# A change to a kernel

A Trainium2 kernel in raw Bass. Each change is traced through the code before it is run; then its result is given, and at the end why.

## The inputs

The reference program's inputs, by name, type and shape:

~~~text
x: float32 [4, 512, 512]
ctx_1024: float32 [4, 512, 256]
g_xattn: float32 [1]
g_ffn: float32 [1]
L0_xattn_in_proj_w: float32 [512, 256]
L0_xattn_conv_w: float32 [512, 4]
L0_xattn_conv_b: float32 [512]
L0_xattn_x_proj_w: float32 [48, 512]
L0_xattn_dt_proj_w: float32 [512, 16]
L0_xattn_dt_proj_b: float32 [512]
L0_xattn_A_log: float32 [512, 16]
L0_xattn_D: float32 [512]
L0_ffn_w_ln1: float32 [512]
L0_ffn_wq: float32 [512, 512]
L0_ffn_bq: float32 [512]
L0_ffn_wk: float32 [512, 512]
L0_ffn_bk: float32 [512]
L0_ffn_wv: float32 [512, 512]
L0_ffn_bv: float32 [512]
L0_ffn_wo: float32 [512, 512]
L0_ffn_w_ln2: float32 [512]
L0_ffn_w_router: float32 [512, 8]
L0_ffn_w_gate_e: float32 [8, 512, 352]
L0_ffn_w_up_e: float32 [8, 512, 352]
L0_ffn_w_down_e: float32 [8, 352, 512]
L0_ffn_w_sh_gate: float32 [512, 1408]
L0_ffn_w_sh_up: float32 [512, 1408]
L0_ffn_w_sh_down: float32 [1408, 512]
L0_ffn_w_sh_eg: float32 [512, 1]
~~~

## The kernel

This version passes the check below. Parts that the changes do not touch are left out, as marked.

~~~python
import numpy as np
from contextlib import ExitStack
import concourse.bass as bass
from concourse import mybir
B, L, H = 4, 512, 512
DC = 256
DI, NS, DR = 512, 16, 16
TAPS = 4
NH, HD = 16, 32
NE, EI = 8, 352
NU = 12
P = 128
T4 = L // P
KC = H // P
HB = 2
TH = HB * T4
CW = [128, 128, 96]
# ... lines 18 to 23 left out
def build(nc, x_in, ctx_in, gates_in, w_in_in, chan_in, xproj_in, dtproj_in, watt_in, bqk_in,
# ... lines 25 to 29 left out
    ds = bass.ds
    SCALE = float(HD) ** -0.5
    ctx = ExitStack()
    with ctx:
        def sem(name):
            return ctx.enter_context(nc.semaphore(name))
# ... lines 36 to 40 left out
        xs = keep("xs", [P, B * T4, H])
        ident = keep("ident", [P, P])
# ... lines 43 to 45 left out
        chan = keep("chan", [P, T4, TAPS + 3 + NS])
# ... lines 47 to 64 left out
        wah = mid("wah", [P, KC, 4 * H], f32r)
# ... lines 66 to 68 left out
        wraw = scn("wraw", [P, 4 * H])
# ... lines 70 to 74 left out
        DL = scn("DL", [P, T4, L])
        DU = scn("DU", [P, T4, L])
        ZS = scn("ZS", [P, T4, L])
        YA = scn("YA", [P, T4, L])
        HS = scn("HS", [P, 2, T4, L])
        GB = scn("GB", [P, 2, T4, L])
        T2, T1 = HS[:, 0], HS[:, 1]
        U2 = GB[:, 0]
        xd = scn("xd", [DR + 2 * NS, L])
        Ct = scn("Ct", [P, T4, NS])
# ... lines 85 to 106 left out
        EX = att("EX", [P, 2, 2, L])
        PT = att("PT", [P, 2, 2, L])
        QB, RC, RS = EX[:, 0], EX[:, 1], PT[:, 0]
        wagain = [t[:].rearrange("p a b l -> p (a b l)") for t in (EX, PT)]
# ... lines 111 to 118 left out
        abn = att("abn", [P, T4, 6])
        amv = att("amv", [P, T4, 2])
# ... lines 121 to 156 left out
        A23 = pb("A23", [P, 2, L])
        A45 = pb("A45", [P, 2, L])
        A67 = pb("A67", [P, 2, L])
        bank = [t[:, k, :] for t in (A01, A23, A45, A67) for k in range(2)]
        Q = bank[0:4]
        DA = bank[4:6]
        HT = bank[6:8]
        SB = [A01, A23]
        PB = A45
        CX, WK = bank[6], bank[7]
        FG, FU, FD = bank[0:2], bank[2:4], bank[4:6]
        EB = bank[6:8]
# ... lines 169 to 172 left out
        const_in = sem("const_in")
        x_in_s = [sem(f"x_loaded{h}") for h in range(2)]
        ctx_in_s = [sem(f"ctx_loaded{h}") for h in range(2)]
        consts = sem("consts")
        scanw_in = [sem(f"scan_weights_loaded{h}") for h in range(2)]
        ddiag_s = sem("ddiag_made")
        rows_made = sem("rows_of_constants_made")
        z_bn, z_mv, z_norm, z_n, z_t, z_done = [sem("z_" + n) for n in
                                                ("stats", "meanvar", "norm", "normed", "tanh", "done")]
        xp_mm, cv_init, cv_tap, u_t, u_done = [sem(n) for n in
                                               ("inproj_ready", "conv_started", "conv_tap", "u_tanh", "u_done")]
        xd_mm, xd_ready, b_stored = sem("xdbl_product"), sem("xdbl_ready"), sem("b_stored")
        bb_in = [sem("b_rows_loaded0"), sem("b_rows_loaded1")]
        ct_mm, ct_ready = sem("c_transposed"), sem("c_ready")
        dt_mm, dt_abs, dt_rel, dt_e, dt_l, dl_done, du_done = [sem("delta_" + n) for n in
                                                               ("product", "abs", "relu", "exp", "log", "done", "times_u")]
        yi_mm, yi_done, zT_ready = sem("du_term_product"), sem("y_started"), sem("z_transposed")
        dA_ready, gb_ready, scan_done = sem("decay_ready"), sem("input_ready"), sem("scan_done")
        hT_ready, y_acc, y_z, x1_done = sem("states_transposed"), sem("y_added"), sem("y_gated"), sem("x1_done")
        wraw_in, wah_done, wal_done = sem("att_weights_loaded"), sem("att_weights_hi"), sem("att_weights_lo")
        attc_in = [sem(f"att_consts_loaded{h}") for h in range(2)]
        rt_split = sem("router_split")
        a_bn, a_mv, a_norm, a_xl, a_hp = [sem("att_" + n) for n in ("stats", "meanvar", "norm", "normed", "scaled")]
        h1_mm, h1_hi, h1_lo = sem("h1_transposed"), sem("h1_hi"), sem("h1_lo")
        v_mm, v_done = sem("v_product"), sem("v_ready")
        qk_mm, qb_ready, rot_mm, rope_c, rope_s, qk_done = [sem(n) for n in
                                                            ("qk_product", "qk_biased", "qk_rotated", "rope_cos", "rope_sin", "qk_ready")]
        s_mm, mx_done, ex_done = sem("scores_ready"), sem("row_max"), sem("probs_ready")
        t_mm, pt_a, pt_b, pv_mm = sem("probs_transposed"), sem("probs_copied_even"), sem("probs_copied_odd"), sem("pv_ready")
        ri_done, p_done, cth_done, ctl_done = [sem(n) for n in
                                               ("row_sum_inverse", "probs_normed", "context_hi", "context_lo")]
        wo_mm, xm_done, xacc_done, sq_done, r2_s, hp2_done = [sem(n) for n in
                                                              ("wo_product", "residual_done", "residual_summed", "square_sum", "rms2", "h2_scaled")]
        h2_mm, hw_done, h2h_done, h2l_done, h2h_kept, h2l_kept, rt_mm, lg_done = [
            sem(n) for n in ("h2_transposed", "h2_weighted", "h2_hi", "h2_lo", "h2_hi_kept", "h2_lo_kept",
                             "router_product", "logits_ready")]
        gt, gt_e, gt_t, att_done = sem("gating_step"), sem("gating_exp"), sem("gating_tanh"), sem("attention_done")
        wg_in, wd_in = sem("gate_up_loaded"), sem("down_loaded")
        wgh_s, wgl_s, wdh_s, wdl_s = sem("gate_up_hi"), sem("gate_up_lo"), sem("down_hi"), sem("down_lo")
        gu_mm, f_t, f_p, f_a, f_ah, f_al = [sem(n) for n in
# ... lines 213 to 218 stand in the diff
        C_G4 = 8
        C4 = 4
        C_X1 = 4
        C_BST = 16
        C_ZT = 1
        C_SC = 8
        C_HT = 8
        C_YA = 4
        C_GB = 4
# ... lines 228 to 231 left out
        NL = 4
        GT = 11 + 4 * TH
        block = ctx.enter_context(nc.Block())
        def beside(unit, before, step, after):
            def run(e, prepare=None):
                for g in range(HB, B):
# ... lines 238 to 242 left out
                    with e.Fori(0, UN - last) as i:
# ... lines 244 to 250 left out
        def column(i, j):
            n = i * (SU // T4) + j // T4
            return slice(n, n + 1) if isinstance(n, int) else ds(n, 1)
        def wait_apart(e, what, value):
            e.wait_ge(const_in, 96)
            e.wait_ge(what, value)
# ... lines 257 to 270 left out
        def _(sp):
# ... lines 272 to 310 left out
            def expert_stage(half):
# ... lines 312 to 321 left out
                else:
# ... lines 323 to 327 left out
                    for g in range(HB, B):
# ... lines 329 to 331 left out
                        sp.wait_ge(xd_ready, g + 1)
                        sp.dma_start(b_scratch[g], exd[DR:DR + NS, :]).then_inc(b_stored, 16)
                        sp.wait_ge(b_stored, 16 * g + 16 + C_BST)
                        with sp.Fori(0, UN) as i:
                            unit(i + (UQ * (g - HB) + UP))
                            for n in range(SU // T4):
                                sp.wait_ge(gb4, T4 * NS * (g - HB) + SU * i + T4 * (n - 2) + T4 + C_G4)
                                sp.dma_start(eBB[:, n % 2, :], b_scratch[g, ds(4 * i + n, 1), :]
                                             .partition_broadcast(P)).then_inc(bb_in[n % 2], 16)
                experts_ended(sp, half)
                sp.dma_start(out[half], xs[:, half * TH:(half + 1) * TH, :]).then_inc(stored, 16)
# ... lines 343 to 348 left out
        def _(pe):
            pe.sem_inc(hT_ready, C_HT)
# ... lines 351 to 355 left out
            def split_product(out_, parts, rhs_parts, n):
                for k in range(n):
                    for j, (a, b) in enumerate(((0, 0), (0, 1), (1, 0))):
                        mm = nc.tensor.matmul(out_, parts[a](k), rhs_parts[b](k),
                                              start=(k == 0 and j == 0), stop=(k == n - 1 and j == 2))
                return mm
            def scan_stage(half):
# ... lines 363 to 365 left out
                    pe.wait_ge(const_in, 96)
                pe.wait_ge(ddiag_s, T4 * (half + 1))
                with pe.Fori(HB * half, HB * half + HB) as g:
                    for et in range(T4):
                        pe.wait_ge(x1_done, T4 * g + et + 1 - T4 + C_X1)
                        for k in range(DC // P):
                            mm = nc.tensor.matmul(Q[et], w_in[:, k, et * P:(et + 1) * P],
# ... lines 373 to 395 stand in the diff
                                                  U2[:, et, tt * P:(tt + 1) * P], ddiag[:, et, :],
                                                  start=True, stop=True)
                        mm.then_inc(yi_mm, 1)
                    pe.wait_ge(z_done, g + 1)
                    for tt in range(T4):
                        pe.wait_ge(yi_done, T4 * g + tt + 1)
                        for rt in range(T4):
                            mm = nc.tensor.transpose(Q[tt][:, rt * P:(rt + 1) * P],
                                                     ZS[:, rt, tt * P:(tt + 1) * P], ident[:])
                        mm.then_inc(zT_ready, 1)
                    with pe.Fori(0, NS // NL) as i:
                        for n in range(NL):
                            step = NS * g + NL * i + n
                            pe.wait_ge(scan_done, T4 * step + T4 + C_SC)
                            for tt in range(T4):
                                pe.wait_ge(y_acc, T4 * step + tt - 1 + C_YA)
                                for et in range(T4):
                                    mm = nc.tensor.transpose(HT[tt % 2][:, et * P:(et + 1) * P],
                                                             HS[:, n % 2, et, tt * P:(tt + 1) * P], ident[:])
                                mm.then_inc(hT_ready, 1)
            def attention_stage(half):
                scan_ended(pe, half)
# ... lines 418 to 425 stand in the diff
                    for k in range(KC):
                        mm = nc.tensor.transpose(bank[k][:, tt * P:(tt + 1) * P],
                                                 hp[:, tt, k * P:(k + 1) * P], ident[:])
                    if tt == T4 - 1:
# ... lines 430 to 435 stand in the diff
                    pe.wait_ge(h1_lo, KC * g + KC)
                    for tt in range(T4):
                        split_product(bank[tt],
                                      [lambda k, w=w: w[:, k, tt * P:(tt + 1) * P] for w in (h1h, h1l)],
                                      [lambda k, w=w: w[:, k, 2 * H:3 * H] for w in (wah, wal)], KC
                                      ).then_inc(v_mm, 1)
                    def product(m):
                        pe.wait_ge(qb_ready, 8 * g + m - 1 + C2)
                        split_product(bank[4 + m % 2],
                                      [lambda k, w=w: w[:, k, m * P:(m + 1) * P] for w in (wah, wal)],
# ... lines 446 to 457 left out
                    def scores(u, a):
                        i, hpair = divmod(u, NH // 2)
                        W = P * (i + 1)
# ... lines 461 to 469 left out
                        mm = nc.tensor.matmul(SB[u % 2][:, a, W - P:W], identb[:], maskb[:],
                                              start=False, stop=True)
                        if a:
                            mm.then_inc(s_mm, 1)
                    def turn(u):
# ... lines 475 to 478 left out
                        for a in range(2):
                            for kb in range(i + 1):
                                mm = nc.tensor.transpose(PB[:, a, kb * P:(kb + 1) * P],
                                                         EX[:, u % 2, a, kb * P:(kb + 1) * P], ident[:])
                        mm.then_inc(t_mm, 1)
                    def weigh(u, a):
# ... lines 485 to 491 left out
                        for kb in range(i + 1):
                            mm = nc.tensor.matmul(CX[r:r + HD, m * P:(m + 1) * P],
# ... lines 494 to 498 left out
                    def finish(i, step):
# ... lines 500 to 507 left out
                        if step == 1:
                            pe.wait_ge(hp2_done, t + 1)
                            for k in range(KC):
                                mm = nc.tensor.transpose(WK[:, k * P:(k + 1) * P],
# ... lines 512 to 540 left out
            def expert_stage(half):
# ... lines 542 to 568 left out
                def before(g, j):
# ... lines 570 to 585 left out
                    if j == 13:
                        wait_apart(pe, xd_ready, g + 1)
                        n3 = DR + 2 * NS
                        for tt in range(T4):
                            mm = nc.tensor.transpose(EB[1][:, tt * n3:(tt + 1) * n3],
# ... lines 591 to 601 left out
                    if j in (26, 27, 28, 29):
# ... lines 603 to 608 left out
                        for et in range(T4):
                            mm = nc.tensor.matmul(EB[tt % 2][:, et * P:(et + 1) * P],
# ... lines 611 to 613 left out
                def step(g, i, j):
# ... lines 615 to 617 left out
                    for tt in range(T4):
                        mm = nc.tensor.transpose(EB[1][:, tt * P:(tt + 1) * P],
                                                 eHS[:, j % 2, tt * P:(tt + 1) * P], ident[:])
                    mm.then_inc(hT_ready, 1)
                def after(g):
                    for tt in range(T4):
                        if tt == 0:
                            pe.wait_ge(scan_done, T4 * NS * (g + 1) + C_SC)
# ... lines 626 to 628 left out
                        for rt in range(T4):
                            mm = nc.tensor.transpose(EB[tt % 2][:, rt * P:(rt + 1) * P],
                                                     eZS[:, rt, tt * P:(tt + 1) * P], ident[:])
                        mm.then_inc(zT_ready, 1)
                if half:
                    with pe.Fori(NU, 2 * NU) as k:
# ... lines 635 to 645 left out
        def _(act):
# ... lines 647 to 649 left out
            def make_consts():
                act.wait_ge(const_in, 96)
                nc.scalar.activation(identb[:], ident[:], ACT.Copy).then_inc(consts, 1)
                nc.scalar.activation(maskb[:], mask[:], ACT.Copy).then_inc(consts, 1)
                nc.scalar.activation(tg[:, 0:2], gates[:], ACT.Tanh).then_inc(consts, 1)
                nc.scalar.activation(aneg[:], chan[:, :, TAPS + 3:], ACT.Exp).then_inc(consts, 1)
                act.wait_ge(consts, 4)
                nc.scalar.activation(aneg[:], aneg[:], ACT.Copy, scale=-1.0).then_inc(consts, 1)
                nc.scalar.activation(tg[:, 2:4], tg[:, 0:2], ACT.Copy, scale=0.5).then_inc(consts, 1)
                nc.scalar.activation(tgq[:], tg[:, 1:2], ACT.Copy, scale=0.25).then_inc(consts, 1)
                act.wait_ge(consts, 7)
            def scan_stage(half):
                if half:
# ... lines 663 to 710 stand in the diff
                            for et in range(T4):
                                act.wait_ge(scan_done, T4 * step + et - 1 + C_SC)
                                nc.scalar.activation(DA[et % 2], DL[:, et, :], ACT.Exp,
                                                     scale=aneg[:, et, ds(NL * i + n, 1)]).then_inc(dA_ready, 1)
            def attention_stage(half):
# ... lines 716 to 725 stand in the diff
                        act.wait_ge(xacc_done, T4 * (g - 1) + tt + 1)
                        act.wait_ge(h2_mm, T4 * (g - 1) + tt + 1)
                    nc.scalar.activation(XL[:, tt, :], xs[:, T4 * g + tt, :], ACT.Identity,
                                         bias=ast[:, 2, tt:tt + 1], scale=ast[:, 1, tt:tt + 1]
                                         ).then_inc(a_xl, 1)
                    act.wait_ge(a_xl, T4 * g + tt + 1)
                    nc.scalar.activation(hp[:, tt, :], XL[:, tt, :], ACT.Copy,
# ... lines 733 to 738 stand in the diff
                    act.wait_ge(h1_mm, g + 1)
                    for k in range(KC):
                        nc.scalar.activation(h1h[:, k, :], bank[k], ACT.Copy, scale=wln[:, 0, k:k + 1]
                                             ).then_inc(h1_hi, 1)
                    for m in range(8):
                        act.wait_ge(qk_mm, 8 * g + m + 1)
                        act.wait_ge(rot_mm, 8 * g + m - 1 + C2)
                        act.wait_ge(rope_c, 8 * g + m - 1 + C2)
                        nc.scalar.activation(QB[:, m % 2, :], bank[4 + m % 2], ACT.Identity,
                                             bias=bqk[:, m:m + 1]).then_inc(qb_ready, 1)
                    def probs(u):
                        i, hpair = divmod(u, NH // 2)
                        W = P * (i + 1)
                        act.wait_ge(mx_done, U0 + u + 1)
                        act.wait_ge(t_mm, U0 + u - 1 + C2)
                        for a in range(2):
                            ins = nc.scalar.activation(EX[:, u % 2, a, 0:W], SB[u % 2][:, a, 0:W], ACT.Exp,
                                                       bias=nm[:, u % 2, a:a + 1],
                                                       accum_out=rs[:, u % 2, a:a + 1])
                        ins.then_inc(ex_done, 1)
                    def copy_even(u):
                        W = P * (u // (NH // 2) + 1)
                        act.wait_ge(t_mm, U0 + u + 1 + C2)
                        act.wait_ge(pv_mm, U0 + u - 1 + C2)
                        nc.scalar.activation(PT[:, u % 2, 0, 0:W], PB[:, 0, 0:W], ACT.Copy).then_inc(pt_a, 1)
                    def finish(i, step):
                        t = T4 * g + i
                        if step == 0:
                            act.wait_ge(pv_mm, U0 + 8 * i + 8 + C2)
                            nc.scalar.activation(cth[:], CX.rearrange("p (k t) -> p k t", k=KC), ACT.Copy
# ... lines 769 to 773 left out
                        if step == 2:
                            act.wait_ge(r2_s, 3 * t + 3)
                            nc.scalar.activation(hp[:, i, :], XL[:, i, :], ACT.Copy,
                                                 scale=r2[:, 1, i:i + 1]).then_inc(hp2_done, 1)
                        if step == 3:
                            act.wait_ge(hw_done, t + 1)
                            nc.scalar.activation(cth[:], hw[:], ACT.Copy).then_inc(h2h_done, 1)
                            nc.scalar.activation(h2h[:, :, ds((g - HB * half) * L + i * P, P)], hw[:], ACT.Copy
# ... lines 782 to 797 left out
            def expert_stage(half):
# ... lines 799 to 808 left out
                def unit(k, place=lambda j: None, more=True):
                    S0 = NG * NCH * k
                    def tanh(s):
                        act.wait_ge(gu_mm, S0 + s + 1 + C1)
                        act.wait_ge(f_p, S0 + s - 1 + C2)
                        nc.scalar.activation(ft[0:CW[s % NCH], s % 2, :], FG[s % 2][0:CW[s % NCH], :], ACT.Tanh,
                                             scale=0.5).then_inc(f_t, 1)
# ... lines 816 to 835 left out
                    for c in range(KC):
                        if more:
                            split(k + 1, c)
                        if c < KC - 1:
                            place(2 * NG * NCH + 1 + c)
                def before(g, j):
                    if j in (2, 4, 6, 8):
                        et = j // 2 - 1
                        act.wait_ge(xp_mm, T4 * g + et + 1)
                        nc.scalar.activation(eDL[:, et, :], EB[et % 2], ACT.Identity,
                                             bias=chan[:, et, TAPS:TAPS + 1],
                                             scale=chan[:, et, TAPS - 1:TAPS]).then_inc(cv_init, 1)
                    if j in (4, 6, 8, 10):
                        et = j // 2 - 2
                        act.wait_ge(cv_tap, 12 * g + 3 * et + 3)
                        nc.scalar.activation(eYA[:, et, :], eDL[:, et, :], ACT.Tanh, scale=0.5).then_inc(u_t4, 1)
                    if j in (7, 9):
                        act.wait_ge(z_norm, 4 * g + 4)
                        for rt in (j - 7, j - 6):
                            nc.scalar.activation(eZS[:, rt, :], xs[:, T4 * g + rt, :], ACT.Identity,
                                                 bias=ezst[:, 3, rt:rt + 1], scale=ezst[:, 1, rt:rt + 1]
                                                 ).then_inc(z_n, 1)
                    if j in (12, 14):
                        act.wait_ge(z_n, T4 * g + T4)
                        act.wait_ge(u_d4, T4 * (g - HB) + T4)
                        nc.scalar.activation(eYA[:, j - 12:j - 10, :], eZS[:, j - 12:j - 10, :], ACT.Tanh,
                                             scale=0.5).then_inc(z_t4, 1)
                    if j == 13:
                        act.wait_ge(xd_mm, g + 1)
                        act.wait_ge(b_stored, 16 * g + C_BST)
                        nc.scalar.activation(exd[:], EB[0][0:DR + 2 * NS, :], ACT.Copy, scale=0.5
                                             ).then_inc(xd_ready, 1)
                    if j == 15:
                        act.wait_ge(ct_mm, g + 1)
                        n3 = DR + 2 * NS
                        nc.scalar.activation(eCt[:], EB[1][:, 0:T4 * n3].rearrange("p (t n) -> p t n", n=n3)
                                             [:, :, DR + NS:n3], ACT.Copy).then_inc(ct_ready, 1)
                    if j in (17, 19, 21, 23):
                        et = (j - 17) // 2
                        act.wait_ge(dt_mm, T4 * g + et + 1)
                        act.wait_ge(z_d4, 2 * (g - HB) + 2)
                        nc.scalar.activation(eYA[:, et, :], EB[et % 2], ACT.Abs,
                                             bias=chan[:, et, TAPS + 1:TAPS + 2]).then_inc(dt_abs, 1)
                    if j == 24:
                        act.wait_ge(dt_abs, T4 * g + T4)
                        nc.scalar.activation(eYA[:], eYA[:], ACT.Exp, scale=-1.0).then_inc(dt_e, 1)
                    if j == 25:
# ... lines 883 to 889 stand in the diff
                    act.wait_ge(scan_done, q + C_SC)
                    nc.scalar.activation(EB[0], eDL[:, j % T4, :], ACT.Exp,
                                         scale=aneg[:, j % T4, column(i, j)]).then_inc(dA_ready, 1)
                for c in range(KC):
                    split(NU * half, c)
                if half:
                    with act.Fori(NU, 2 * NU - 1) as k:
# ... lines 897 to 906 left out
        def _(dve):
            dve.sem_inc(x1_done, C_X1)
            dve.sem_inc(scan_done, C_SC)
            dve.sem_inc(y_acc, C_YA)
# ... lines 911 to 916 left out
            def stats(rows, six, two, s_six, s_two, g):
                for t in range(T4):
                    nc.vector.bn_stats(six[:, t, :], rows[:, ds(T4 * g + t, 1), :]).then_inc(s_six, 1)
                dve.wait_ge(s_six, (T4 + 1) * g + T4)
                nc.vector.memset(tick[:], 0.0).then_inc(s_six, 1)
                for t in range(T4):
                    nc.vector.bn_aggr(two[:, t, :], six[:, t, :]).then_inc(s_two, 1)
            def scan_stage(half):
                if half:
                    experts_ended(dve, half - 1)
                dve.wait_ge(const_in, 96)
                dve.wait_ge(consts, 7)
                dve.wait_ge(x_in_s[half], 16)
                for et in range(T4):
                    nc.vector.tensor_scalar(ddiag[:, et, :], ident[:], chan[:, et, TAPS + 2:TAPS + 3], 0.5,
# ... lines 932 to 979 stand in the diff
                        nc.vector.tensor_tensor(YA[:, tt, :], Q[tt], YA[:, tt, :], ALU.mult).then_inc(y_z, 1)
                    for tt in range(T4):
                        dve.wait_ge(y_z, T4 * g + tt + 1)
                        nc.vector.scalar_tensor_tensor(xs[:, ds(T4 * g + tt, 1), :], YA[:, tt, :], tg[:, 2:3],
                                                       xs[:, ds(T4 * g + tt, 1), :], ALU.mult, ALU.add
                                                       ).then_inc(x1_done, 1)
            def attention_stage(half):
                scan_ended(dve, half)
# ... lines 988 to 999 stand in the diff
                        dve.wait_ge(h1_hi, KC * g + k + 1)
                        nc.vector.scalar_tensor_tensor(h1l[:, k, :], bank[k], wln[:, 0, k:k + 1],
                                                       h1h[:, k, :].bitcast(f32), ALU.mult, ALU.subtract
                                                       ).then_inc(h1_lo, 1)
                    for tt in range(T4):
                        dve.wait_ge(v_mm, T4 * g + tt + 1)
                        nc.vector.tensor_tensor(V[:, tt, :], bank[tt], bvb[:], ALU.add).then_inc(v_done, 1)
                    for m in range(8):
# ... lines 1008 to 1014 left out
                        nc.vector.scalar_tensor_tensor(QK[:, m, :], RC[:, m % 2, :], f, RS[:, m % 2, :],
                                                       ALU.mult, ALU.add).then_inc(qk_done, 1)
                    def row_max(u):
                        W = P * (u // (NH // 2) + 1)
# ... lines 1019 to 1021 left out
                    def norm_probs(u):
                        W = P * (u // (NH // 2) + 1)
# ... lines 1024 to 1026 left out
                        for a in range(2):
                            ins = nc.vector.tensor_scalar(EX[:, u % 2, a, 0:W], EX[:, u % 2, a, 0:W],
                                                          ri[:, u % 2, a:a + 1], None, ALU.mult)
                        ins.then_inc(p_done, 1)
                    def copy_odd(u):
                        W = P * (u // (NH // 2) + 1)
# ... lines 1033 to 1073 left out
            def gating(half):
# ... lines 1075 to 1103 left out
                step_(nc.vector.tensor_tensor(cc[:, 0], cc[:, 0], cc[:, 1], ALU.add))
                dve.wait_ge(gt_t, half + 1)
                step_(nc.vector.tensor_scalar(gs[:, 0, :], gs[:, 3, :], 1.0, tgq[:, 0:1], ALU.add, ALU.mult))
# ... lines 1107 to 1110 left out
            def expert_stage(half):
# ... lines 1112 to 1114 left out
                def unit(k, place=lambda j, late=False: None, more=True):
                    S0 = NG * NCH * k
                    def act_of(s):
# ... lines 1118 to 1120 left out
                        nc.vector.scalar_tensor_tensor(fp[rows, s % 2, :], ft[rows, s % 2, :], 1.0,
                                                       FG[s % 2][rows, :], ALU.add, ALU.mult).then_inc(f_p, 1)
# ... lines 1123 to 1127 left out
                    def add(tt):
                        dve.wait_ge(d_mm, TH * k + tt + 1 + C1)
                        dve.wait_ge(d_acc, TH * k + tt - TH + 1 + C_DA)
                        w = k - NU * half
                        w = slice(w, w + 1) if isinstance(w, int) else ds(w, 1)
                        nc.vector.scalar_tensor_tensor(xs[:, TH * half + tt, :], FD[tt % 2],
                                                       cmb[:, TH * half + tt, w],
                                                       xs[:, TH * half + tt, :], ALU.mult, ALU.add
                                                       ).then_inc(d_acc, 1)
# ... lines 1137 to 1150 stand in the diff
                        place(D0 + n)
                        add(2 * n - 1)
                        add(2 * n)
                        place(D0 + n, True)
                    add(TH - 1)
                def before(g, j, late=False):
                    if not late:
                        return
                    if j < 2:
                        for t in (2 * j, 2 * j + 1):
                            nc.vector.bn_stats(ebn[:, t, :], xs[:, T4 * g + t, :]).then_inc(z_bn, 1)
# ... lines 1162 to 1166 left out
                    if j in (2, 4, 6, 8):
                        et = j // 2 - 1
                        dve.wait_ge(cv_init, T4 * g + et + 1)
                        for sh in range(1, TAPS):
                            if sh > 1:
                                dve.wait_ge(cv_tap, 12 * g + 3 * et + sh - 1)
                            tap = TAPS - 1 - sh
                            nc.vector.scalar_tensor_tensor(eDL[:, et, sh:L], EB[et % 2][:, 0:L - sh],
                                                           chan[:, et, tap:tap + 1], eDL[:, et, sh:L],
                                                           ALU.mult, ALU.add).then_inc(cv_tap, 1)
                    if j in (4, 6, 8, 10):
                        et = j // 2 - 2
                        dve.wait_ge(u_t4, T4 * (g - HB) + et + 1)
                        nc.vector.scalar_tensor_tensor(eDU[:, et, :], eYA[:, et, :], 1.0, eDL[:, et, :],
                                                       ALU.add, ALU.mult).then_inc(u_d4, 1)
                    if j in (13, 15):
                        dve.wait_ge(z_t4, 2 * (g - HB) + (j - 13) // 2 + 1)
                        r = slice(j - 13, j - 11)
                        nc.vector.scalar_tensor_tensor(eZS[:, r, :], eYA[:, r, :], 1.0, eZS[:, r, :],
# ... lines 1186 to 1198 stand in the diff
                        nc.vector.tensor_copy(eYA[:, tt, :], EB[tt % 2]).then_inc(yi_done, 1)
                    if j == 31:
                        nc.vector.scalar_tensor_tensor(eDU[:], eDU[:], 0.5, eDL[:], ALU.mult, ALU.mult
                                                       ).then_inc(du_done, 1)
                def step(g, i, j, late=False):
                    q = nth(g, i, j)
                    r = q - T4 * NS * HB
                    if not late:
                        dve.wait_ge(gb4, r + 1 + C_G4)
                        dve.wait_ge(dA_ready, q + 1)
                        dve.wait_ge(hT_ready, q - 1 + C_HT)
                        nc.vector.tensor_tensor_scan(eHS[:, j % 2, :], EB[0], eGB[:, j % 2, :],
                                                     0.0, ALU.mult, ALU.add).then_inc(scan_done, 1)
                    else:
                        dve.wait_ge(hT_ready, q + 1 + C_HT)
                        dve.wait_ge(y4, r - T4 + 1 + C4)
                        et = j % T4
                        for tt in range(T4):
                            ins = nc.vector.scalar_tensor_tensor(eYA[:, tt, et * P:(et + 1) * P],
# ... lines 1218 to 1220 left out
                                                                 ALU.mult, ALU.add)
                        ins.then_inc(y4, 1)
                def first(g):
                    dve.wait_ge(yi_done, T4 * g + T4)
                    dve.wait_ge(du_done, g + 1)
                def after(g):
# ... lines 1227 to 1231 left out
                    for tt in range(T4):
                        dve.wait_ge(y_z, T4 * g + tt + 1)
                        nc.vector.scalar_tensor_tensor(xs[:, T4 * g + tt, :], eYA[:, tt, :], tg[:, 2:3],
                                                       xs[:, T4 * g + tt, :], ALU.mult, ALU.add
                                                       ).then_inc(x1_done, 1)
                if half:
                    with dve.Fori(NU, 2 * NU) as k:
                        unit(k)
                else:
                    for et in range(T4):
                        nc.vector.tensor_scalar(eddiag[:, et, :], ident[:], chan[:, et, TAPS + 2:TAPS + 3], 0.5,
# ... lines 1243 to 1404 left out
    chan = np.concatenate([a["L0_xattn_conv_w"], a["L0_xattn_conv_b"][:, None], a["L0_xattn_dt_proj_b"][:, None],
                           a["L0_xattn_D"][:, None], a["L0_xattn_A_log"]], axis=1)
# ... lines 1407 to 1451 left out
~~~

## The check

Each version is built for the chip and then run in the instruction-level simulator with its race detector on. The run must end, and the outputs must be finite and agree with the reference within bounds. A version can fail by a data race, a semaphore race, a deadlock, NaN or inf, wrong values, a read of memory that it has not written, or a refusal by the build. The simulator fills memory that was never written with NaN and refuses most reads of bytes that still belong to an earlier tile.

## Change 1, to the kernel above

~~~diff
--- before.py
+++ after.py
@@ -213,6 +213,7 @@
                                             ("gate_up_product", "gate_tanh", "gate_done", "act_ready", "act_hi", "act_lo")]
         d_mm, d_acc, stored = sem("down_product"), sem("down_added"), sem("out_stored")
         z_t4, z_d4, u_t4, u_d4 = [sem(n) for n in ("z_tanh_part", "z_done_part", "u_tanh_part", "u_done_part")]
+        dt_l4, dl4 = sem("delta_log_part"), sem("delta_done_part")
         gb4, y4 = sem("input_part_ready"), sem("y_part_added")
         watt_in_s = [sem("att_weights_loaded_even"), sem("att_weights_loaded_odd")]
         wah2, wal2 = sem("att_weights_hi_again"), sem("att_weights_lo_again")
@@ -373,23 +374,25 @@
                                                   cT[:, ds(g - HB * half, 1), k, :],
                                                   start=(k == 0), stop=(k == DC // P - 1))
                         mm.then_inc(xp_mm, 1)
-                    pe.wait_ge(u_done, g + 1)
                     for et in range(T4):
+                        pe.wait_ge(u_done, T4 * g + et + 1)
                         mm = nc.tensor.matmul(Q[0][0:DR + 2 * NS, :], xproj[:, et, :], U2[:, et, :],
                                               start=(et == 0), stop=(et == T4 - 1))
                     mm.then_inc(xd_mm, 1)
-                    wait_apart(pe, xd_ready, g + 1)
+                    pe.wait_ge(xd_ready, g + 1)
                     n3 = DR + 2 * NS
-                    for tt in range(T4):
-                        mm = nc.tensor.transpose(Q[1][:, tt * n3:(tt + 1) * n3],
-                                                 xd[:, tt * P:(tt + 1) * P], ident[0:n3, 0:n3])
-                    mm.then_inc(ct_mm, 1)
                     for et in range(T4):
+                        if et == 2:
+                            for tt in range(T4):
+                                mm = nc.tensor.transpose(Q[1][:, tt * n3:(tt + 1) * n3],
+                                                         xd[:, tt * P:(tt + 1) * P], ident[0:n3, 0:n3])
+                            mm.then_inc(ct_mm, 1)
                         if et == 3:
                             pe.wait_ge(ct_ready, g + 1)
                         nc.tensor.matmul(Q[(et + 2) % T4], dtproj[:, et * P:(et + 1) * P], xd[0:DR, :],
                                          start=True, stop=True).then_inc(dt_mm, 1)
                     pe.wait_ge(dt_rel, T4 * g + T4)
+                    pe.wait_ge(dt_abs, T4 * g + T4)
                     for tt in range(T4):
                         for et in range(T4):
                             mm = nc.tensor.matmul(Q[tt][:, et * P:(et + 1) * P],
@@ -418,8 +421,6 @@
                 pe.wait_ge(attc_in[half], 80)
                 pe.wait_ge(consts, 7)
                 pe.wait_ge(rt_split, 2 * (half + 1))
-                if half:
-                    pe.wait_ge(wal2, KC)
                 def turn_rows(g, tt):
                     pe.wait_ge(ex_done, 32 * g + C2)
                     pe.wait_ge(a_hp, T4 * g + tt + 1)
@@ -430,6 +431,8 @@
                         mm.then_inc(h1_mm, 1)
                 for tt in range(T4):
                     turn_rows(HB * half, tt)
+                if half:
+                    pe.wait_ge(wal2, KC)
                 for g in range(HB * half, HB * half + HB):
                     U0 = 32 * g
                     pe.wait_ge(h1_hi, KC * g + KC)
@@ -663,48 +666,45 @@
                     experts_ended(act, half - 1)
                 act.wait_ge(x_in_s[half], 16)
                 with act.Fori(HB * half, HB * half + HB) as g:
+                    for et in range(T4):
+                        act.wait_ge(xp_mm, T4 * g + et + 1)
+                        nc.scalar.activation(T1[:, et, :], Q[et], ACT.Identity,
+                                             bias=chan[:, et, TAPS:TAPS + 1],
+                                             scale=chan[:, et, TAPS - 1:TAPS]).then_inc(cv_init, 1)
                     act.wait_ge(z_norm, 4 * g + 4)
                     act.wait_ge(zT_ready, T4 * g + C_ZT)
                     for rt in range(T4):
                         nc.scalar.activation(ZS[:, rt, :], xs[:, ds(T4 * g + rt, 1), :], ACT.Identity,
                                              bias=zst[:, 3, rt:rt + 1], scale=zst[:, 1, rt:rt + 1]
                                              ).then_inc(z_n, 1)
+                    for et in range(T4):
+                        act.wait_ge(cv_tap, 12 * g + 3 * et + 3)
+                        nc.scalar.activation(T2[:, et, :], T1[:, et, :], ACT.Tanh, scale=0.5).then_inc(u_t, 1)
                     act.wait_ge(z_n, T4 * g + T4)
+                    act.wait_ge(u_done, T4 * g + T4)
                     nc.scalar.activation(T2, ZS[:], ACT.Tanh, scale=0.5).then_inc(z_t, 1)
-                    for et in range(T4):
-                        act.wait_ge(xp_mm, T4 * g + et + 1)
-                        nc.scalar.activation(T1[:, et, :], Q[et], ACT.Identity,
-                                             bias=chan[:, et, TAPS:TAPS + 1],
-                                             scale=chan[:, et, TAPS - 1:TAPS]).then_inc(cv_init, 1)
-                    for c in range(KC // HB):
-                        act.wait_ge(wraw_in, 16 * ((KC // HB) * g + c + 1))
-                        nc.scalar.activation(wah[:, ds((g - HB * half) * (KC // HB) + c, 1), :], wraw[:],
-                                             ACT.Copy).then_inc(wah_done, 1)
-                        if c == 0:
-                            act.wait_ge(cv_tap, 12 * g + 12)
-                            act.wait_ge(z_done, g + 1)
-                            nc.scalar.activation(T2, T1, ACT.Tanh, scale=0.5).then_inc(u_t, 1)
                     act.wait_ge(xd_mm, g + 1)
                     act.wait_ge(b_stored, 16 * g + C_BST)
                     nc.scalar.activation(xd[:], Q[0][0:DR + 2 * NS, :], ACT.Copy, scale=0.5).then_inc(xd_ready, 1)
-                    act.wait_ge(ct_mm, g + 1)
                     n3 = DR + 2 * NS
-                    nc.scalar.activation(Ct[:], Q[1][:, 0:T4 * n3].rearrange("p (t n) -> p t n", n=n3)[:, :, DR + NS:n3],
-                                         ACT.Copy).then_inc(ct_ready, 1)
                     for et in range(T4):
+                        if et == 2:
+                            act.wait_ge(ct_mm, g + 1)
+                            nc.scalar.activation(Ct[:], Q[1][:, 0:T4 * n3].rearrange("p (t n) -> p t n", n=n3)
+                                                 [:, :, DR + NS:n3], ACT.Copy).then_inc(ct_ready, 1)
                         act.wait_ge(dt_mm, T4 * g + et + 1)
                         nc.scalar.activation(T1[:, et, :], Q[(et + 2) % T4], ACT.Abs,
                                              bias=chan[:, et, TAPS + 1:TAPS + 2]).then_inc(dt_abs, 1)
-                        nc.scalar.activation(DL[:, et, :], Q[(et + 2) % T4], ACT.Relu,
-                                             bias=chan[:, et, TAPS + 1:TAPS + 2]).then_inc(dt_rel, 1)
                     act.wait_ge(dt_abs, T4 * g + T4)
                     nc.scalar.activation(T1, T1, ACT.Exp, scale=-1.0).then_inc(dt_e, 1)
                     act.wait_ge(dt_e, g + 1)
-                    nc.scalar.activation(T1, T1, ACT.Ln, bias=1.0).then_inc(dt_l, 1)
-                    for tt in range(T4):
-                        act.wait_ge(yi_mm, T4 * g + tt + 1)
-                        nc.scalar.activation(YA[:, tt, :], Q[tt], ACT.Copy).then_inc(yi_done, 1)
-                    act.wait_ge(dl_done, g + 1)
+                    for et in range(T4):
+                        nc.scalar.activation(T1[:, et, :], T1[:, et, :], ACT.Ln, bias=1.0).then_inc(dt_l4, 1)
+                    for c in range(KC // HB):
+                        act.wait_ge(wraw_in, 16 * ((KC // HB) * g + c + 1))
+                        nc.scalar.activation(wah[:, ds(g * (KC // HB) + c, 1), :], wraw[:],
+                                             ACT.Copy).then_inc(wah_done, 1)
+                    act.wait_ge(dl4, T4 * g + T4)
                     with act.Fori(0, NS // NL) as i:
                         for n in range(NL):
                             step = NS * g + NL * i + n
@@ -716,10 +716,6 @@
                 scan_ended(act, half)
                 act.wait_ge(attc_in[half], 80)
                 nc.scalar.activation(rth[:], rtw[:], ACT.Copy).then_inc(rt_split, 1)
-                if half:
-                    for c in range(KC):
-                        act.wait_ge(watt_in_s[c % 2], 16 * (c // 2 + 1))
-                        nc.scalar.activation(wah[:, c, :], wagain[c % 2], ACT.Copy).then_inc(wah2, 1)
                 def norm_rows(g, tt):
                     act.wait_ge(a_norm, 8 * g + 8)
                     if g % HB:
@@ -733,6 +729,10 @@
                                          scale=ast[:, 6, tt:tt + 1]).then_inc(a_hp, 1)
                 for tt in range(T4):
                     norm_rows(HB * half, tt)
+                if half:
+                    for c in range(KC):
+                        act.wait_ge(watt_in_s[c % 2], 16 * (c // 2 + 1))
+                        nc.scalar.activation(wah[:, c, :], wagain[c % 2], ACT.Copy).then_inc(wah2, 1)
                 for g in range(HB * half, HB * half + HB):
                     U0 = 32 * g
                     more = g % HB < HB - 1
@@ -883,7 +883,7 @@
                         act.wait_ge(dt_e, g + 1)
                         nc.scalar.activation(eYA[:], eYA[:], ACT.Ln, bias=1.0).then_inc(dt_l, 1)
                 def first(g):
-                    act.wait_ge(dl_done, g + 1)
+                    act.wait_ge(dl_done, g + 1 - HB)
                     act.wait_ge(yi_done, T4 * g + T4)
                 def step(g, i, j):
                     q = nth(g, i, j)
@@ -932,48 +932,62 @@
                                             ALU.mult, ALU.mult).then_inc(ddiag_s, 1)
                 with dve.Fori(HB * half, HB * half + HB) as g:
                     stats(xs, bn6, mv, z_bn, z_mv, g)
-                    dve.wait_ge(z_t, g + 1)
-                    nc.vector.scalar_tensor_tensor(ZS[:], T2, 1.0, ZS[:], ALU.add, ALU.mult).then_inc(z_done, 1)
-                    for j in range(TAPS - 1):
-                        sh = TAPS - 1 - (TAPS - 2 - j)
-                        tap = TAPS - 1 - sh
-                        for et in range(T4):
-                            if j == 0:
-                                dve.wait_ge(cv_init, T4 * g + et + 1)
-                            else:
-                                dve.wait_ge(cv_tap, 12 * g + T4 * (j - 1) + et + 1)
+                    for et in range(T4):
+                        dve.wait_ge(cv_init, T4 * g + et + 1)
+                        for sh in range(1, TAPS):
+                            if sh > 1:
+                                dve.wait_ge(cv_tap, 12 * g + 3 * et + sh - 1)
+                            tap = TAPS - 1 - sh
                             nc.vector.scalar_tensor_tensor(T1[:, et, sh:L], Q[et][:, 0:L - sh],
                                                            chan[:, et, tap:tap + 1], T1[:, et, sh:L],
                                                            ALU.mult, ALU.add).then_inc(cv_tap, 1)
-                    dve.wait_ge(u_t, g + 1)
-                    nc.vector.scalar_tensor_tensor(U2, T2, 1.0, T1, ALU.add, ALU.mult).then_inc(u_done, 1)
-                    dve.wait_ge(dt_l, g + 1)
-                    nc.vector.tensor_tensor(DL[:], DL[:], T1, ALU.add).then_inc(dl_done, 1)
-                    dve.wait_ge(dl_done, g + 1)
-                    nc.vector.scalar_tensor_tensor(DU[:], U2, 0.5, DL[:], ALU.mult, ALU.mult).then_inc(du_done, 1)
+                    for et in range(T4):
+                        dve.wait_ge(u_t, T4 * g + et + 1)
+                        nc.vector.scalar_tensor_tensor(U2[:, et, :], T2[:, et, :], 1.0, T1[:, et, :],
+                                                       ALU.add, ALU.mult).then_inc(u_done, 1)
+                    dve.wait_ge(z_t, g + 1)
+                    nc.vector.scalar_tensor_tensor(ZS[:], T2, 1.0, ZS[:], ALU.add, ALU.mult).then_inc(z_done, 1)
+                    for et in range(T4):
+                        dve.wait_ge(dt_abs, T4 * g + et + 1)
+                        nc.vector.tensor_scalar(DL[:, et, :], Q[(et + 2) % T4], chan[:, et, TAPS + 1:TAPS + 2],
+                                                0.0, ALU.add, ALU.max).then_inc(dt_rel, 1)
+                    for tt in range(T4):
+                        dve.wait_ge(yi_mm, T4 * g + tt + 1)
+                        nc.vector.tensor_copy(YA[:, tt, :], Q[tt]).then_inc(yi_done, 1)
+                    for et in range(T4):
+                        dve.wait_ge(dt_l4, T4 * g + et + 1)
+                        nc.vector.tensor_tensor(DL[:, et, :], DL[:, et, :], T1[:, et, :], ALU.add).then_inc(dl4, 1)
+                    for et in range(T4):
+                        dve.wait_ge(dl4, T4 * g + et + 1)
+                        ins = nc.vector.scalar_tensor_tensor(DU[:, et, :], U2[:, et, :], 0.5, DL[:, et, :],
+                                                             ALU.mult, ALU.mult)
+                    ins.then_inc(du_done, 1)
                     wait_apart(dve, yi_done, T4 * g + T4)
-                    with dve.Fori(0, NS // NL) as i:
-                        def scans(n):
-                            step = NS * g + NL * i + n
-                            dve.wait_ge(gb_ready, step + 1 + C_GB)
-                            dve.wait_ge(hT_ready, T4 * step - T4 + C_HT)
-                            for et in range(T4):
-                                dve.wait_ge(dA_ready, T4 * step + et + 1)
-                                nc.vector.tensor_tensor_scan(HS[:, n % 2, et, :], DA[et % 2], GB[:, n % 2, et, :],
-                                                             0.0, ALU.mult, ALU.add).then_inc(scan_done, 1)
-                        def sums(n):
-                            step = NS * g + NL * i + n
-                            for tt in range(T4):
-                                dve.wait_ge(hT_ready, T4 * step + tt + 1 + C_HT)
-                                dve.wait_ge(y_acc, T4 * step + tt - T4 + 1 + C_YA)
-                                nc.vector.scalar_tensor_tensor(YA[:, tt, :], HT[tt % 2],
-                                                               Ct[:, tt, ds(NL * i + n, 1)], YA[:, tt, :],
-                                                               ALU.mult, ALU.add).then_inc(y_acc, 1)
-                        scans(0)
-                        for n in range(1, NL):
-                            scans(n)
-                            sums(n - 1)
-                        sums(NL - 1)
+                    def scans(i, n):
+                        step = NS * g + NL * i + n
+                        dve.wait_ge(gb_ready, step + 1 + C_GB)
+                        dve.wait_ge(hT_ready, T4 * step - T4 + C_HT)
+                        for et in range(T4):
+                            dve.wait_ge(dA_ready, T4 * step + et + 1)
+                            nc.vector.tensor_tensor_scan(HS[:, n % 2, et, :], DA[et % 2], GB[:, n % 2, et, :],
+                                                         0.0, ALU.mult, ALU.add).then_inc(scan_done, 1)
+                    def sums(i, n):
+                        step = NS * g + NL * i + n
+                        for tt in range(T4):
+                            dve.wait_ge(hT_ready, T4 * step + tt + 1 + C_HT)
+                            dve.wait_ge(y_acc, T4 * step + tt - T4 + 1 + C_YA)
+                            nc.vector.scalar_tensor_tensor(YA[:, tt, :], HT[tt % 2],
+                                                           Ct[:, tt, ds(NL * i + n, 1)], YA[:, tt, :],
+                                                           ALU.mult, ALU.add).then_inc(y_acc, 1)
+                    scans(0, 0)
+                    with dve.Fori(0, NS // NL - 1) as i:
+                        for n in range(NL):
+                            scans(i, n + 1)
+                            sums(i, n)
+                    for n in range(NL):
+                        if n < NL - 1:
+                            scans(NS // NL - 1, n + 1)
+                        sums(NS // NL - 1, n)
                     for tt in range(T4):
                         dve.wait_ge(y_acc, T4 * NS * g + T4 * (NS - 1) + tt + 1 + C_YA)
                         dve.wait_ge(zT_ready, T4 * g + tt + 1 + C_ZT)
@@ -988,12 +1002,12 @@
                 dve.wait_ge(attc_in[half], 80)
                 dve.wait_ge(rt_split, 2 * half + 1)
                 nc.vector.tensor_tensor(rtl[:], rtw[:], rth[:].bitcast(f32), ALU.subtract).then_inc(rt_split, 1)
+                stats(xs, abn, amv, a_bn, a_mv, HB * half)
                 if half:
                     for c in range(KC):
                         dve.wait_ge(wah2, c + 1)
                         nc.vector.tensor_tensor(wal[:, c, :], wagain[c % 2], wah[:, c, :].bitcast(f32),
                                                 ALU.subtract).then_inc(wal2, 1)
-                stats(xs, abn, amv, a_bn, a_mv, HB * half)
                 for g in range(HB * half, HB * half + HB):
                     U0 = 32 * g
                     for k in range(KC):
@@ -1137,14 +1151,14 @@
                     for s in range(NG * NCH):
                         place(2 * s)
                         if s:
+                            place(2 * s - 1, True)
                             act_of(s - 1)
-                            place(2 * s - 1, True)
                         place(2 * s + 1)
                         place(2 * s, True)
                     D0 = 2 * NG * NCH
                     place(D0)
+                    place(D0 - 1, True)
                     act_of(NG * NCH - 1)
-                    place(D0 - 1, True)
                     add(0)
                     place(D0, True)
                     for n in range(1, T4):
@@ -1186,13 +1200,13 @@
                                                        ALU.add, ALU.mult).then_inc(z_d4, 1)
                     if j in (17, 19, 21, 23):
                         et = (j - 17) // 2
-                        dve.wait_ge(dt_mm, T4 * g + et + 1)
+                        dve.wait_ge(dt_abs, T4 * g + et + 1)
                         nc.vector.tensor_scalar(eDL[:, et, :], EB[et % 2], chan[:, et, TAPS + 1:TAPS + 2], 0.0,
                                                 ALU.add, ALU.max).then_inc(dt_rel, 1)
                     if j == 26:
-                        dve.wait_ge(dt_l, g + 1)
+                        dve.wait_ge(dt_l, g + 1 - HB)
                         nc.vector.tensor_tensor(eDL[:], eDL[:], eYA[:], ALU.add).then_inc(dl_done, 1)
-                        dve.wait_ge(dl_done, g + 1)
+                        dve.wait_ge(dl_done, g + 1 - HB)
                     if j in (27, 28, 29, 30):
                         tt = j - 27
                         dve.wait_ge(yi_mm, T4 * g + tt + 1)
~~~

### Trace

1. Hunks in order.
- Semaphores `dt_l4` and `dl4` are added.
- PE scan: `u_done` counts per `et`, a plain `xd_ready` wait replaces `wait_apart`, the C transposes into Q[1] move to `et == 2`, and a `dt_abs` wait is added.
- PE attention: the `wal2` wait moves behind `turn_rows`.
- Act scan: `cv_init` comes first, the u tanh is per `et`, the z tanh follows u, Relu and the YA copy leave, Ln is per `et`, and the `wah` copies move later with index `g * (KC // HB) + c`.
- Act attention: `norm_rows` goes before the `wah2` copies.
- Act and DVE experts: `dl_done` and `dt_l` counts are reduced by HB, `dt_rel` waits for `dt_abs`, and late places go before `act_of`.
- DVE scan: tap order, U2, DL, YA and DU are rewritten, and the scan loop is peeled by one step.
- DVE attention: `stats` goes before `wal`.

2. `wah[:, ds(g * (KC // HB) + c, 1), :]`. `wah` has KC = 4 slices. g = 0, 1 give 0..3, but g = 2, 3 would give 4..7. Is scan_stage(1) called? The printed expert stage runs groups `range(HB, B)` on SP with `xd_ready, g + 1`, and PE and Act have `before(g, j)` incrementing the same `xp_mm`, `cv_init` and `xd_ready` at g = 2, 3. A second scan stage would repeat those groups. Half 1 also refills `wah` through `wagain`. So g stays 0..1 and the index is in range, equal to the old one at half 0.

3. Taps. `cv_tap` becomes et-major: et = 0 ends at 12g+3, et = 3 at 12g+12. DVE waits `12 * g + 3 * et + sh - 1` before sh > 1, so et = 1, sh = 2 waits 12g+4, which is its own first tap. Act reads T1[et] at 12g+3et+3, which is complete. Act reads Q[et] before DVE does, because of `cv_init`; meanwhile Act is on Q[et+1], another bank.

4. At g = 1, Act writes T1 = HS[:,1] first. Are old HS reads finished? `xp_mm` follows PE's `x1_done` wait. x1 is issued after DVE waited for every final `y_acc`, which needs every `hT_ready`. The reads are over.

5. U and z through T2. The u tanh writes T2[et]; DVE makes U2 at `u_t` 4g+et+1. Act overwrites T2 with the z tanh after `u_done` 4g+4, so all reads of T2 and T1 are over. DVE takes `z_t` next. Act needs only `u_done`, which precedes `z_t` on DVE: no cycle. U2 = GB[:,0] at g = 1 overwrites bytes that the prior scans consumed on DVE itself, and the final `scan_done` lies behind `y_acc`.

6. PE product into Q[0] waits `u_done` 4g+1. That implies `u_t` and hence cv_tap 3 of et = 0, so the tap reads of Q[0] ended. For et = 1..3 the bank stays Q[0], so later taps on Q[1..3] do not meet it. After all four, Q[2] and Q[3] are free for dt et = 0, 1.

7. Transposes and dt. `xd_ready` is still waited before the first reader of xd. dt 0 → Q[2], dt 1 → Q[3], C → Q[1], dt 2 → Q[0] (already copied to xd), dt 3 → Q[1] after `ct_ready`. Act does abs 0, abs 1, then waits `ct_mm`, which PE issues without needing Act. No cycle. The body of `wait_apart` beyond its printed lines is not visible; the dropped `const_in` was met at stage start.

8. Abs and relu share a bank: could Act and DVE read it together? PSUM collisions count reads against reads, as the Trainium skill's PSUM page states. DVE waits `dt_abs` 4g+et+1 first, and by then Act is on another bank. PE writes yi after `dt_rel` and `dt_abs` 4g+4. The expert form has the same guard now.

9. DL and DU. The DL add reads `dt_rel` output; DVE has waited `yi_mm`, which PE gives only after `dt_rel` 4g+4. T1 comes with `dt_l4` 4g+et+1. DU waits `dl4` 4g+et+1. Only the last DU increments `du_done`; the Vector queue is strict FIFO by the PSUM page, and du_done still rises once per g. PE's U2 reads end at `yi_mm`, before DU and so before a consumer of `du_done` may refill GB. Act's decay waits `dl4` 4g+4.

10. YA copy moves to DVE. PE's z transposes into Q[tt] wait `yi_done` 4g+tt+1. `wait_apart(dve, yi_done, ...)` stands before sums read YA. Counts reach 8 in the scan and continue at `T4 * g` in experts.

11. Late `wah` copies: the second needs `wraw_in`, refilled after the low-part consumer (left out). Ln is already issued before them, so `dl4` and `du_done` do not depend on `wah`. A consumer waiting for either can advance.

12. Peeled scan. scans(0,0); i = 0..2 run scans(i,1..4) with sums(i,0..3); then i = 3 runs scans 1..3 and sums 0..3. Step i=0, n+1=4 uses HS slot 0 and waits hT_ready 4·4−4+8 = 20, that is steps 0..2 transposed, so slot 0's step 2 is out. sums(2) has run by then, so PE's `y_acc` waits for step 2 were met. All 16 steps occur once. Column 4·3+3 = 15 is the last.

13. Scan step 0 writes T2's bytes after ZS read them. `yi_done` and `dl4` come from later DVE instructions, and T1's readers are waited through `dl4`.

14. Counts with −HB: `dl_done` and `dt_l` are no longer raised in the scan. g = 2 expects 1, and one increment comes from j = 26 and j = 25. `du_done` keeps g + 1. Hidden waiters on GpSimd are left out.

15. Attention half 1: DVE stats → a_norm → Act norm_rows → PE turn_rows, none needing `wal2`. Then Act wah2, DVE wal2, and PE waits wal2 before the products. XL and hp are not the EX/PT staging. No cycle.

16. Expert order: late(2s−1) now precedes `act_of(s-1)`. Could PE's step(2s−1) sit behind a product needing f_p(s−1)? PE's unit order is left out. DVE already ran step(2s) before `act_of(s-1)`, so Act had to reach place 2s without it; for PE the printed lines only show hT up to 2s−2 was needed. This remains open, with no printed line making a cycle.

17. Weighing: no printed fault. The riskiest access is T2's reuse by the z tanh, closed by `act.wait_ge(u_done, T4 * g + T4)`; the riskiest order is step 16. The forecast is that it passes.

Verdict before the run: it passes the check (chance of passing: 80 in 100).

### Result

The version passed the check.

## Why change 1 passed

A near version failed with a data race:

~~~text
PsumBankConflict: PSUM bank conflict (core 0): Activation READ(A23) and the earlier DVE READ(A23) both use PSUM bank 2, partitions 0-31, and nothing orders them: the earlier instruction is DVE instruction #31 and engine Activation is only synchronized with DVE instructions through #29.
[cut]
~~~

From that version to this one (the hunks that bear on the fault; 2 others are left out):

~~~diff
--- before.py
+++ after.py
@@ -947,5 +949,5 @@
                     nc.vector.scalar_tensor_tensor(ZS[:], T2, 1.0, ZS[:], ALU.add, ALU.mult).then_inc(z_done, 1)
                     for et in range(T4):
-                        dve.wait_ge(dt_mm, T4 * g + et + 1)
+                        dve.wait_ge(dt_abs, T4 * g + et + 1)
                         nc.vector.tensor_scalar(DL[:, et, :], Q[(et + 2) % T4], chan[:, et, TAPS + 1:TAPS + 2],
                                                 0.0, ALU.add, ALU.max).then_inc(dt_rel, 1)
@@ -1199,5 +1201,5 @@
                     if j in (17, 19, 21, 23):
                         et = (j - 17) // 2
-                        dve.wait_ge(dt_mm, T4 * g + et + 1)
+                        dve.wait_ge(dt_abs, T4 * g + et + 1)
                         nc.vector.tensor_scalar(eDL[:, et, :], EB[et % 2], chan[:, et, TAPS + 1:TAPS + 2], 0.0,
                                                 ALU.add, ALU.max).then_inc(dt_rel, 1)
~~~

The easiest place to break is the Relu's move from Activation to DVE. In the earlier kernel Activation read each `Q[(et + 2) % T4]` twice in its own queue. Now Activation's Abs and DVE's `tensor_scalar` read the same PSUM bank.

The near version let both start on `dt_mm`, so nothing ordered the two reads. The message names bank 2 of A23, which is `Q[2]`, used at et = 0. The pair is likely Abs and relu. Counting printed DVE compute instructions (4 ddiag, 9 in stats, 12 taps, 4 for U2, 1 for ZS) makes the first relu #31 and the last U2 #29. The latter is what `act.wait_ge(u_done, T4 * g + T4)` waits for in this version; whether the near version had that line is not printed, and Activation's `xd_mm` wait reaches the same point through PE.

The rule is in the message and the Trainium skill's PSUM page: two engines on one bank and quadrant collide, reads against reads included. On a chip the page gives an error and wrong data.

Here `dve.wait_ge(dt_abs, T4 * g + et + 1)` starts relu after Abs on that bank, and PE refills only after `dt_rel` and `dt_abs`.

The expert stage had the `dt_mm` wait in the kernel before the change too. There `act_of` ran ahead of the late place and likely ordered the reads; its waits are left out. The new order lacks that shelter, and `dt_abs` replaces it; the expert stage with `dt_mm` under the new order: not run.

The trace in hindsight. The forecast was right. Step 8 decided it: it asked whether Activation and DVE could read one bank together, applied the read-against-read rule and closed it with `dt_abs`, in the scan and in the expert stage. Steps 11 and 16 rested on left-out lines (the `wraw` refill and PE's unit order), step 14 left hidden GpSimd waiters open, and step 15 assumed the placement of XL and hp, whose allocations are left out. The pass settles these for the simulator's run only. The final weighing named T2's reuse as riskiest, while the near run shows the shared bank was the more exposed place.

To carry over. When one of two PSUM reads by one engine moves to another engine, check that a semaphore orders the two reads of that bank, since waiting only for the matmul leaves them free to collide.
